# A change to a kernel

A Trainium2 kernel in Tile for eight cores. Each change is traced through the code before it is run; then its result is given, and at the end why.

## The inputs

From the reference program:

~~~python
kernel_name = 'mk_sandwich_d1_jaxref_r8_c51f67'
~~~

The reference program's inputs, by name, type and shape, before any split over the cores:

~~~text
L0_attn_hidden_states: bfloat16 [1, 1024, 256]
L0_attn_q_a_w: bfloat16 [192, 256]
L0_attn_q_a_ln_w: bfloat16 [192]
L0_attn_q_b_w: bfloat16 [3072, 192]
L0_attn_kv_a_w: bfloat16 [1088, 256]
L0_attn_kv_a_ln_w: bfloat16 [64]
L0_attn_kv_b_w: bfloat16 [4096, 64]
L0_attn_o_w: bfloat16 [256, 2048]
L0_attn_sp_q_w: bfloat16 [256, 256]
L0_attn_sp_k_w: bfloat16 [256, 256]
L0_attn_sp_v_w: bfloat16 [256, 256]
L0_attn_sp_o_w: bfloat16 [256, 256]
L0_attn_gate_w: bfloat16 [2, 256]
L0_attn_gate_b: bfloat16 [2]
L0_ffn_up_kernel: bfloat16 [256, 1024]
L0_ffn_up_bias: bfloat16 [1024]
L0_ffn_down_kernel: bfloat16 [1024, 256]
L0_ffn_down_bias: bfloat16 [256]
~~~

## The kernel

This version passes the check below.

~~~python
import numpy as np
import ml_dtypes
from concourse import bass, mybir
BF = mybir.dt.bfloat16
F32 = mybir.dt.float32
I32 = mybir.dt.int32
ACT = mybir.ActivationFunctionType
OP = mybir.AluOpType
AX = mybir.AxisListType
ROWS = ("core_a", "core_b", "hbm")
GROUPS = [list(range(8))]
SC_MAIN = 192.0 ** -0.5
SC_PAT = 0.25
L_MIN, L_MAX = 1e-25, 1e25
def input_shard_spec():
    return {
        "L0_attn_hidden_states": (None, ROWS, None),
        "L0_attn_q_b_w": (ROWS, None),
        "L0_attn_kv_b_w": (ROWS, None),
        "L0_attn_o_w": (None, ROWS),
        "L0_attn_sp_q_w": (ROWS, None),
        "L0_attn_sp_k_w": (ROWS, None),
        "L0_attn_sp_v_w": (ROWS, None),
        "L0_ffn_up_kernel": (None, ROWS),
        "L0_ffn_down_kernel": (ROWS, None),
    }
def _rope_tables():
    inv = 1.0 / 10000.0 ** (np.arange(0, 64, 2, dtype=np.float32) / 64)
    ang = np.outer(inv, np.arange(1024, dtype=np.float32)).astype(np.float32)
    ang = np.tile(ang, (4, 1)).reshape(128, 2, 512)
    sign = np.where(np.arange(128) % 64 < 32, -1.0, 1.0)[:, None, None]
    return np.stack([np.cos(ang), sign * np.sin(ang)], 2).astype(ml_dtypes.bfloat16)
def kernel(tc, ins, outs):
    nc = tc.nc
    rope_d = nc.inline_tensor(_rope_tables(), name="rope_tab")
    pid = nc.sync.partition_id()
    with (
        tc.sbuf_pool(name="sb", bufs=1) as sb,
        tc.sbuf_pool(name="pp", bufs=6) as pp,
        tc.sbuf_pool(name="fb", bufs=2) as fb,
        tc.psum_pool(name="ps", bufs=3) as ps,
        tc.psum_pool(name="pb", bufs=1) as pb,
        tc.psum_pool(name="pa", bufs=1) as pa,
        tc.manual_schedule(),
    ):
        _body(tc, nc, ins, outs[0], rope_d, pid, sb, pp, fb, ps, pb, pa)
def _body(tc, nc, ins, out_d, rope_d, pid, sb, pp, fb, ps, pb, pa):
    def s_tile(shape=(128, 2, 512), dt=F32):
        return ps.tile(list(shape), dt, name="s", tag="s")
    def a_tile(shape, dt):
        return pa.tile(shape, dt, name="a", tag="a")
    def b_tile(shape=(128, 512), dt=F32):
        return pb.tile(list(shape), dt, name="b", tag="b")
    def T(shape, dt, name):
        return sb.tile(shape, dt, name=name)
    qa = ins["L0_attn_q_a_w"]
    kva = ins["L0_attn_kv_a_w"]
    qb = ins["L0_attn_q_b_w"]
    x = T([128, 256], BF, "x")
    w1 = T([128, 256], BF, "w1")
    w2 = T([128, 256], BF, "w2")
    w3 = T([128, 256], BF, "w3")
    w4 = T([128, 256], BF, "w4")
    qbn = T([128, 2, 192], BF, "qbn")
    qbp = T([128, 192], BF, "qbp")
    kvb = T([128, 4, 64], BF, "kvb")
    lnq = T([128, 2], BF, "lnq")
    lnk = T([128, 1], BF, "lnk")
    gb = T([128, 2], BF, "gb")
    rope = T([128, 2, 2, 512], BF, "rope")
    wq = T([128, 512], BF, "wq")
    ow = T([128, 2, 256], BF, "ow")
    spo = T([128, 2, 256], BF, "spo")
    ubias = T([1, 1024], BF, "ubias")
    dbias = T([1, 256], BF, "dbias")
    nc.scalar.preload_act_table_set("abs_reciprocal_sqrt_and_small")
    nc.sync.dma_start(out=x[:], in_=ins["L0_attn_hidden_states"][0, :, :])
    nc.scalar.dma_start(out=w3[34:66, :], in_=ins["L0_attn_sp_q_w"][:, :])
    nc.sync.dma_start(out=w1[:], in_=qa[0:128, :])
    nc.sync.dma_start(out=w2[0:64, :], in_=qa[128:192, :])
    nc.scalar.dma_start(out=w3[66:98, :], in_=ins["L0_attn_sp_k_w"][:, :])
    nc.scalar.dma_start(out=qbn[:], in_=qb[:, :].rearrange("(h r) c -> r h c", h=2)[0:128])
    nc.sync.dma_start(out=kvb[:], in_=ins["L0_attn_kv_b_w"][:, :].rearrange("(g d) c -> d g c", g=4))
    qln = ins["L0_attn_q_a_ln_w"]
    kln = ins["L0_attn_kv_a_ln_w"]
    for hh in range(2):
        nc.sync.dma_start(out=qbp[64 * hh:64 * hh + 64, :], in_=qb[192 * hh + 128:192 * hh + 192, :])
    nc.sync.dma_start(out=gb[:], in_=ins["L0_attn_gate_b"][:].unsqueeze(0).broadcast_to([128, 2]))
    nc.sync.dma_start(out=lnk[0:64, :], in_=kln[:].unsqueeze(1))
    nc.sync.dma_start(out=lnk[64:128, :], in_=kln[:].unsqueeze(1))
    nc.sync.dma_start(out=w4[:], in_=kva[bass.ds(pid * 128 + 64, 128), :])
    nc.sync.dma_start(out=rope[:], in_=rope_d[:, :, :, :])
    idt = T([128, 128], BF, "idt")
    ident = idt[:]
    nc.gpsimd.memset(ident, 0.0)
    nc.gpsimd.affine_select(out=ident, in_=ident, compare_op=OP.not_equal, fill=1.0, base=0,
                            pattern=[[-1, 128]], channel_multiplier=1)
    nc.gpsimd.dma_start(out=w2[64:128, :], in_=kva[0:64, :])
    nc.gpsimd.dma_start(out=w3[2:34, :], in_=ins["L0_attn_sp_v_w"][:, :])
    nc.gpsimd.dma_start(out=w3[0:2, :], in_=ins["L0_attn_gate_w"][:, :])
    nc.gpsimd.dma_start(out=lnq[0:64, 1:2], in_=qln[128:192].unsqueeze(1))
    nc.gpsimd.dma_start(out=lnq[:, 0:1], in_=qln[0:128].unsqueeze(1))
    zt = T([128, 512], BF, "zt")
    nc.vector.memset(zt[:], 0.0)
    def warm(t, k, n=256):
        for _ in range(k):
            nc.tensor.matmul(t, lhsT=zt[:, 0:128], rhs=zt[:, 0:n], start=True, stop=True, skip_group_check=True)
    ones = T([1, 128], BF, "ones")
    eps5 = T([128, 1], F32, "eps5")
    eps6 = T([128, 1], F32, "eps6")
    vown = T([128, 72], BF, "vown")
    PQ = T([128, 1024], BF, "PQ")
    PK = T([128, 1024], BF, "PK")
    wTp = T([128, 2, 256], BF, "wTp")
    pv = T([128, 8, 2, 17], BF, "pv")
    nc.vector.memset(eps5[:], 1e-5)
    nc.vector.memset(eps6[:], 1e-6)
    nc.vector.memset(ones[:], 1.0)
    nc.vector.memset(wTp[:], 0.0)
    nc.vector.memset(pv[:, :, :, 16:17], 1.0)
    onesb = T([128, 1], BF, "onesb")
    nc.vector.memset(onesb[:], 1.0)
    nc.vector.memset(vown[:, 64:72], 0.0)
    nc.vector.memset(vown[:, 64:66], 1.0)
    hT_all = T([128, 8, 2, 128], BF, "hT_all")
    hqT_all = T([128, 8, 2, 128], BF, "hqT_all")
    V = T([128, 8, 72], BF, "V")
    K0 = T([128, 8, 128], BF, "K0")
    K1 = T([128, 8, 128], BF, "K1")
    wovd = T([128, 8, 2, 256], BF, "wovd")
    upq_all = T([128, 8, 2, 128], BF, "upq_all")
    dnq_all = T([128, 8, 256], BF, "dnq_all")
    rc0 = T([128, 8, 64], BF, "rc0")
    rc1 = T([128, 8, 64], BF, "rc1")
    rcp = T([128, 8, 32], BF, "rcp")
    fl_all = T([128, 8, 16], BF, "fl_all")
    res_all = T([128, 8, 256], BF, "res_all")
    cc_ctx = tc.collective(replica_groups=GROUPS, shared_outs=[hT_all[:], hqT_all[:], V[:], K0[64:128], K1[0:64],
                           wovd[:], upq_all[:], dnq_all[:], rc0[:], rc1[:], rcp[:], res_all[:], fl_all[:]], sems=13)
    with cc_ctx as cc:
        sems = list(cc.sems)
        def send(dst, src, pat, sem, rearr=False):
            kw = {"rearrange" if rearr else "repeat": pat}
            return cc.remote_dma_broadcast_einops(dst, src, remote_sem=sem, **kw)
        def stats(src, name):
            st = T([128, 6], F32, name + "st")
            mv = T([128, 2], F32, name + "mv")
            rs = T([128, 1], F32, name + "rs")
            nc.vector.bn_stats(out=st[:], in_=src)
            nc.vector.bn_aggr(out=mv[:], in_=st[:])
            nc.scalar.activation(out=rs[:], in_=mv[:, 1:2], func=ACT.Abs_reciprocal_sqrt, bias=eps5[:])
            nc.scalar.preload_act_table_set("natural_log_exp_and_others")
            return mv, rs
        mv, rs = stats(x[:], "l0")
        h = T([128, 256], BF, "h")
        for c in range(2):
            cs = slice(128 * c, 128 * c + 128)
            nc.vector.tensor_scalar(out=h[:, cs], in0=x[:, cs], scalar1=mv[:, 0:1], scalar2=rs[:], op0=OP.subtract, op1=OP.mult)
        wT = T([128, 2, 354], BF, "wT")
        tw = b_tile((128, 2, 512), BF)
        dz = s_tile()
        m1 = s_tile()
        warm(dz[:, 0, :], 6, 512)
        for c in range(2):
            nc.tensor.transpose(tw[:, c, 0:128], w1[:, 128 * c:128 * c + 128], ident)
        hT = T([128, 2, 128], BF, "hT")
        ht_ps = a_tile([128, 128], BF)
        nc.tensor.transpose(ht_ps[:], h[:, 0:128], ident)
        nc.tensor.matmul(dz[:, 1, 0:128], lhsT=h[:, 128:256], rhs=ident, start=True, stop=True)
        nc.vector.tensor_copy(hT[:, 0, :], ht_ps[:])
        nc.vector.tensor_copy(hT[:, 1, :], dz[:, 1, 0:128])
        tw3 = a_tile([128, 2, 98], BF)
        for c in range(2):
            nc.tensor.transpose(tw3[:, c, :], w3[0:98, 128 * c:128 * c + 128], ident[0:98, 0:98])
        for c in range(2):
            nc.tensor.transpose(tw[:, c, 128:256], w2[:, 128 * c:128 * c + 128], ident)
        i0 = [send(hT_all[:, :, c, :], hT[:, c, :], "R p n -> S p R n", sems[12 * c]) for c in range(2)]
        lnqf = T([128, 1], F32, "lnqf")
        nc.scalar.copy(wT[:, :, 256:290], tw3[:, :, 0:34])
        wv = wTp[:].rearrange("p c (k r h d) -> p c k r h d", k=2, r=2, h=2)
        for k in range(2):
            for r in range(2):
                nc.scalar.copy(wv[:, :, k, r, :, 0:16], tw3[:, :, 34 + 32 * k:66 + 32 * k].rearrange("p c (h d) -> p c h d", h=2))
        nc.vector.tensor_copy(wT[:, :, 0:256], tw[:, :, 0:256])
        nc.vector.tensor_copy(lnqf[:], lnq[:, 0:1])
        nat = a_tile([128, 512], F32)
        warm(dz[:, 0, :], 2, 512)
        for c in range(2):
            nc.tensor.matmul(nat[:, 0:258], lhsT=hT[:, c, :], rhs=wT[:, c, 0:258], start=(c == 0), stop=(c == 1))
        for c, n in ((0, 128), (1, 64)):
            cs = slice(128 * c, 128 * c + n)
            for col, wd, l, r in ((0, 64, qbp[:, cs], ident[:, 0:64]), (64, 64, qbn[:, 0, cs], kvb[:, 0, :]),
                                  (128, 64, qbn[:, 1, cs], kvb[:, 2, :]), (192, 64, qbp[:, cs], ident[:, 64:128])):
                nc.tensor.matmul(m1[0:n, c, col:col + wd], lhsT=l, rhs=r, start=(col == 0), stop=True, skip_group_check=True)
        mw = T([128, 2, 256], BF, "mw")
        nc.vector.memset(mw[64:128, 1, :], 0.0)
        nc.vector.tensor_scalar(out=mw[:, 0, :], in0=m1[:, 0, 0:256], scalar1=lnqf[:], scalar2=None, op0=OP.mult)
        nc.vector.tensor_scalar(out=mw[0:64, 1, :], in0=m1[0:64, 1, 0:256], scalar1=lnq[0:64, 1:2], scalar2=None, op0=OP.mult)
        ss = T([128, 2], F32, "ss")
        junk = T([128, 192], BF, "junk")
        rr = T([128, 2], F32, "rr")
        gt = T([128, 6], F32, "gt")
        nc.scalar.activation(out=junk[:], in_=nat[:, 0:192], func=ACT.Square, scale=192.0 ** -0.5, accum_out=ss[:, 0:1])
        nc.scalar.activation(out=junk[:, 0:64], in_=nat[:, 192:256], func=ACT.Square, scale=0.125, accum_out=ss[:, 1:2])
        nc.scalar.activation(out=rr[:], in_=ss[:], func=ACT.Ln, bias=eps6[:])
        nc.scalar.activation(out=rr[:], in_=rr[:], func=ACT.Exp, scale=-0.5)
        def proj(dst, wtile, cols, src, g):
            for c in range(2):
                nc.tensor.matmul(dst, lhsT=wtile[:, c, cols], rhs=src[:, 4 * g:4 * g + 4, c, :], start=(c == 0), stop=(c == 1))
        def half(g):
            return slice(512 * g, 512 * g + 512)
        pqt = s_tile()[:, 0, :]
        pkt = s_tile()[:, 0, :]
        for c in range(2):
            cc.wait_inc(sems[12 * c], i0[c], acquire=[hT_all[:, :, c, :]])
            for q, t in enumerate((pqt, pkt)):
                nc.tensor.matmul(t, lhsT=wTp[:, c, 128 * q:128 * q + 128], rhs=hT_all[:, 0:4, c, :], start=(c == 0), stop=(c == 1))
        nc.scalar.copy(PQ[:, half(0)], pqt)
        hq = T([128, 256], BF, "hq")
        hqT = T([128, 2, 128], BF, "hqT")
        cT = T([128, 128], BF, "cT")
        cdup = T([128, 2, 64], BF, "cdup")
        nc.vector.tensor_scalar(out=hq[:], in0=h[:], scalar1=rr[:, 0:1], scalar2=None, op0=OP.mult)
        nc.vector.tensor_copy(PK[:, 0:256], pkt[:, 0:256])
        nc.vector.tensor_scalar(out=cdup[:], in0=nat[:, 192:256].unsqueeze(1).broadcast_to([128, 2, 64]), scalar1=rr[:, 1:2],
                                scalar2=None, op0=OP.mult)
        nc.vector.tensor_tensor(out=gt[:, 0:2], in0=nat[:, 256:258], in1=gb[:], op=OP.add)
        nc.vector.tensor_copy(PK[:, 256:512], pkt[:, 256:512])
        Wq = T([128, 2, 256], BF, "Wq")
        m2 = b_tile((128, 2, 256), F32)
        for f in range(2):
            for c, ww in enumerate((w1, w2)):
                nc.tensor.matmul(m2[:, f, :], lhsT=ww[:, 128 * f:128 * f + 128], rhs=mw[:, c, :], start=(f == 0 and c == 0),
                                 stop=(c == 1), skip_group_check=True)
        Q0 = T([128, 1024], BF, "Q0")
        Q1 = T([128, 1024], BF, "Q1")
        owT = T([128, 2, 256], BF, "owT")
        spoT = T([128, 2, 256], BF, "spoT")
        G = T([128, 8, 2], F32, "G")
        ctx = T([128, 2, 8, 64], BF, "ctx")
        ctp = T([128, 8, 32], BF, "ctp")
        wk = T([128, 2, 128], BF, "wk")
        RA = {}
        def bg_hq():
            hqct = a_tile([128, 3, 128], BF)
            for c in range(2):
                nc.tensor.transpose(hqct[:, c, :], hq[:, 128 * c:128 * c + 128], ident)
            nc.tensor.transpose(hqct[:, 2, :], cdup[:].rearrange("p a b -> p (a b)"), ident)
            nc.vector.tensor_copy(hqT[:], hqct[:, 0:2, :])
            RA["i1"] = send(hqT_all[:], hqT[:], "R p c n -> S p R c n", sems[1])
            nc.vector.tensor_scalar(out=cT[:], in0=hqct[:, 2, :], scalar1=lnk[:], scalar2=None, op0=OP.mult)
            i = send(K0[64:128], cT[64:128, :], "R p n -> S p R n", sems[2])
            i += send(K1[0:64], cT[0:64, :], "R p n -> S p R n", sems[2])
            RA["i2"] = i
        def bg_pk1():
            t = s_tile()
            proj(t[:, 0, :], wTp, slice(128, 256), hT_all, 1)
            for c in range(2):
                nc.tensor.matmul(t[:, 1, 128 * c:128 * c + 128], lhsT=w4[:, 128 * c:128 * c + 128], rhs=ident, start=(c == 0),
                                 stop=True, skip_group_check=True)
            nc.vector.tensor_copy(PK[:, half(1)], t[:, 0, :])
            bg_Wq()
            nc.vector.tensor_copy(wk[:], t[:, 1, 0:256].rearrange("p (c n) -> p c n", c=2))
        def bg_Wq():
            nc.vector.tensor_copy(Wq[:], m2[:])
        def bg_pq1():
            t = b_tile()
            proj(t[:], wTp, slice(0, 128), hT_all, 1)
            nc.vector.tensor_copy(PQ[:, half(1)], t[:])
        def bg_pv():
            pvt = a_tile([128, 8, 2, 16], F32)
            for r in range(8):
                for c in range(2):
                    nc.tensor.matmul(pvt[:, r], lhsT=hT_all[:, r, c, :], rhs=wT[:, c, 258:290], start=(r == 0 and c == 0),
                                     stop=(c == 1), skip_group_check=True)
            nc.vector.tensor_copy(pv[:, :, :, 0:16], pvt[:])
        def rot_load(dst, src, p0, n):
            for a in range(p0, p0 + n, 64):
                nc.sync.dma_start(out=dst[a:a + 32, :], in_=src[a + 32:a + 64, :])
                (nc.gpsimd if n > 64 else nc.sync).dma_start(out=dst[a + 32:a + 64, :], in_=src[a:a + 32, :])
        def bg_k(g):
            t = b_tile()
            proj(t[:], wk, slice(0, 128), hT_all, g)
            ra, rb = RA["k", g] = T([128, 512], BF, f"rak{g}"), T([128, 512], BF, f"rbk{g}")
            nc.vector.tensor_copy(ra[:], t[:])
            rot_load(rb, ra, 0, 128)
        def fin_k(g, part):
            ra, rb = RA["k", g]
            if part == 0:
                nc.gpsimd.tensor_tensor(out=ra[:], in0=ra[:], in1=rope[:, g, 0, :], op=OP.mult)
                nc.gpsimd.tensor_tensor(out=rb[:], in0=rb[:], in1=rope[:, g, 1, :], op=OP.mult)
                return
            for b, K in enumerate((K0, K1)):
                rs_ = slice(64 * b, 64 * b + 64)
                nc.vector.tensor_tensor(out=K[rs_, 4 * g:4 * g + 4, :].rearrange("p a b -> p (a b)"), in0=ra[rs_, :], in1=rb[rs_, :],
                                        op=OP.add)
        QB = (Q0, Q1)
        def bg_q(g, j):
            t = b_tile()
            proj(t[:], Wq, slice(128 * j, 128 * j + 128), hqT_all, g)
            if j == 0:
                RA["q", g] = T([128, 512], BF, f"rbq{g}")
            nc.vector.tensor_copy(QB[j][:, half(g)], t[:])
            rot_load(RA["q", g], QB[j][:, half(g)], 64 * j, 64)
        def fin_q(g, part):
            rb = RA["q", g]
            eng = nc.gpsimd if part else nc.vector
            Q = QB[part]
            rs_ = slice(64 * part, 64 * part + 64)
            eng.tensor_tensor(out=rb[rs_, :], in0=rb[rs_, :], in1=rope[rs_, g, 1, :], op=OP.mult)
            eng.tensor_tensor(out=Q[rs_, half(g)], in0=Q[rs_, half(g)], in1=rope[rs_, g, 0, :], op=OP.mult)
            eng.tensor_tensor(out=Q[rs_, half(g)], in0=Q[rs_, half(g)], in1=rb[rs_, :], op=OP.add)
        def bg_gate():
            nc.vector.tensor_copy(vown[:, 0:64], cdup[:, 0, :])
            nc.vector.tensor_tensor(out=gt[:, 2:3], in0=gt[:, 1:2], in1=gt[:, 0:1], op=OP.subtract)
            nc.vector.tensor_tensor(out=gt[:, 3:4], in0=gt[:, 0:1], in1=gt[:, 1:2], op=OP.subtract)
            nc.scalar.activation(out=gt[:, 2:4], in_=gt[:, 2:4], func=ACT.Exp)
        xc = T([128, 256], F32, "xc")
        vxe = T([128, 1], F32, "vxe")
        def bg_gate2():
            nc.gpsimd.tensor_scalar(out=vxe[:], in0=mv[:, 1:2], scalar1=1e-5, scalar2=None, op0=OP.add)
            nc.gpsimd.tensor_scalar(out=xc[:], in0=x[:], scalar1=mv[:, 0:1], scalar2=None, op0=OP.subtract)
            nc.vector.tensor_scalar(out=gt[:, 2:4], in0=gt[:, 2:4], scalar1=1.0, scalar2=None, op0=OP.add)
            nc.vector.reciprocal(gt[:, 0:2], gt[:, 2:4])
            nc.vector.tensor_copy(vown[:, 66:68], gt[:, 0:2])
            nc.vector.tensor_tensor(out=vown[:, 68:70], in0=gt[:, 0:2], in1=vown[:, 66:68], op=OP.subtract)
        def bg_bgloads():
            nc.sync.dma_start(out=wq[:, 0:256].rearrange("p (c n) -> p c n", c=2),
                              in_=ins["L0_ffn_up_kernel"][:, :].rearrange("(c p) n -> p c n", p=128))
            nc.sync.dma_start(out=wq[:, 256:512], in_=ins["L0_ffn_down_kernel"][:, :])
            nc.sync.dma_start(out=ow[:], in_=ins["L0_attn_o_w"][:, :].rearrange("(c p) n -> p c n", p=128))
            nc.sync.dma_start(out=spo[:], in_=ins["L0_attn_sp_o_w"][:, :].rearrange("(c p) n -> p c n", p=128))
            nc.sync.dma_start(out=ubias[:], in_=ins["L0_ffn_up_bias"][:].unsqueeze(0))
            nc.sync.dma_start(out=dbias[:], in_=ins["L0_ffn_down_bias"][:].unsqueeze(0))
        def bg_owT(src, dst):
            t = a_tile([128, 2, 256], BF)
            for c in range(2):
                for d in range(2):
                    nc.tensor.transpose(t[:, d, 128 * c:128 * c + 128], src[:, c, 128 * d:128 * d + 128], ident)
            nc.vector.tensor_copy(dst[:], t[:])
        wov = T([128, 2, 256], BF, "wov")
        wsum = T([128, 2, 2], F32, "wsum")
        def centre(w, k):
            p = nc.gpsimd if k else nc.vector
            nc.vector.tensor_reduce(out=wsum[:, k, :], in_=w[:], axis=AX.X, op=OP.add)
            p.tensor_scalar(out=wsum[:, k, :], in0=wsum[:, k, :], scalar1=1.0 / 256, scalar2=None, op0=OP.mult)
            for d in range(2):
                p.tensor_scalar(out=w[:, d, :], in0=w[:, d, :], scalar1=wsum[:, k, d:d + 1], scalar2=None, op0=OP.subtract)
        def bg_wov():
            t = b_tile((128, 2, 256), F32)
            for hd in range(2):
                for d in range(2):
                    nc.tensor.matmul(t[64 * d:64 * d + 64, hd, :], lhsT=kvb[:, 2 * hd + 1, :], rhs=owT[:, hd, :],
                                     start=(hd == 0), stop=True, skip_group_check=True)
            nc.vector.tensor_scalar(out=wov[:], in0=t[:], scalar1=lnk[:], scalar2=None, op0=OP.mult)
        wt = T([128, 16, 32], BF, "wt")
        am = T([128, 16], F32, "am")
        iv = T([128, 16], F32, "iv")
        xq = T([128, 16, 32], F32, "xq")
        c2 = T([128, 16, 32], F32, "c2")
        c4 = T([128, 16, 32], F32, "c4")
        wqq = T([128, 512], BF, "wqq")
        def bg_quant():
            v = p = nc.vector
            yield v.transpose(wt[:].rearrange("p a b -> p (a b)"), wq[:])
            yield v.tensor_reduce(out=am[:], in_=wt[:], axis=AX.X, op=OP.max, apply_absolute_value=True)
            v.tensor_scalar(out=am[:], in0=am[:], scalar1=1e-30, scalar2=None, op0=OP.max)
            v.tensor_scalar(out=am[:].bitcast(I32), in0=am[:].bitcast(I32), scalar1=0x7F800000, scalar2=None, op0=OP.bitwise_and)
            v.reciprocal(iv[:], am[:])
            v.tensor_scalar(out=iv[:], in0=iv[:], scalar1=4.0 * (1.0 + 2.0 ** -10), scalar2=None, op0=OP.mult)
            yield v.tensor_scalar(out=am[:], in0=am[:], scalar1=0.25, scalar2=None, op0=OP.mult)
            yield p.tensor_tensor(out=xq[:], in0=wt[:], in1=iv[:].unsqueeze(2).broadcast_to([128, 16, 32]), op=OP.mult)
            yield v.tensor_scalar(out=xq[:], in0=xq[:], scalar1=6.0, scalar2=-6.0, op0=OP.min, op1=OP.max)
            yield v.tensor_scalar(out=c2[:].bitcast(I32), in0=xq[:].bitcast(I32), scalar1=0x7F800000, scalar2=None, op0=OP.bitwise_and)
            yield v.tensor_scalar(out=c2[:], in0=c2[:], scalar1=1.0, scalar2=None, op0=OP.max)
            yield v.scalar_tensor_tensor(out=c4[:], in0=c2[:], scalar=1.5 * 2.0 ** 22, in1=xq[:], op0=OP.mult, op1=OP.add)
            yield v.scalar_tensor_tensor(out=xq[:], in0=c2[:], scalar=-1.5 * 2.0 ** 22, in1=c4[:], op0=OP.mult, op1=OP.add)
            yield v.tensor_tensor(out=wt[:], in0=xq[:], in1=am[:].unsqueeze(2).broadcast_to([128, 16, 32]), op=OP.mult)
            yield v.transpose(wqq[:], wt[:].rearrange("p a b -> p (a b)"))
        def pstats(src, name):
            st = T([128, 6], F32, name + "st")
            mv = T([128, 2], F32, name + "mv")
            rs = T([128, 1], F32, name + "rs")
            nc.vector.bn_stats(out=st[:], in_=src)
            nc.vector.bn_aggr(out=mv[:], in_=st[:])
            nc.scalar.activation(out=rs[:], in_=mv[:, 1:2], func=ACT.Abs_reciprocal_sqrt, bias=eps5[:])
            return mv, rs
        def post(at, sfx, hook=lambda: None):
            v = nc.vector
            v1, rs1, rs2, cv, t1 = (T([128, 1], F32, n + sfx) for n in ("v1", "rs1", "rs2", "cv", "t1"))
            jk = T([128, 256], BF, "jk" + sfx)
            jq = T([128, 256], BF, "jq" + sfx)
            y1 = T([128, 256], F32, "y1" + sfx)
            nc.scalar.activation(out=jq[:], in_=at, func=ACT.Square, scale=1.0 / 16, accum_out=v1[:])
            v.scalar_tensor_tensor(out=jk[:], in0=at, scalar=2.0 / 256, in1=xc[:], op0=OP.mult, op1=OP.mult, accum_out=cv[:])
            nc.scalar.activation(out=rs1[:], in_=v1[:], func=ACT.Abs_reciprocal_sqrt, bias=eps5[:])
            nc.scalar.activation(out=t1[:], in_=v1[:], func=ACT.Identity, scale=rs1[:], bias=cv[:])
            nc.scalar.activation(out=rs2[:], in_=t1[:], func=ACT.Abs_reciprocal_sqrt, scale=rs1[:], bias=vxe[:])
            nc.scalar.preload_act_table_set("gelu_apprx_tanh_and_others")
            v.scalar_tensor_tensor(out=y1[:], in0=at, scalar=rs1[:], in1=x[:], op0=OP.mult, op1=OP.add)
            h2 = T([128, 256], BF, "h2" + sfx)
            h2T = T([128, 2, 128], BF, "h2T" + sfx)
            v.tensor_scalar(out=h2[:], in0=y1[:], scalar1=mv[:, 0:1], scalar2=rs2[:], op0=OP.subtract, op1=OP.mult)
            FS = ((0, 3), (3, 6), (6, 8))
            ups = [s_tile((128, 4, 128)) for _ in FS]
            for (f0, f1), up in zip(FS, ups):
                for f in range(f0, f1):
                    nc.tensor.matmul(up[:, f - f0, :], lhsT=ubias[:, 128 * f:128 * f + 128], rhs=ones[:], start=(f == f0),
                                     stop=False, skip_group_check=True)
            warm(b_tile()[:], 5, 512)
            h2_ps = b_tile((128, 2, 128), BF)
            dn = a_tile([128, 512], F32)
            dno = dn[:, 0:256]
            for c in range(2):
                nc.tensor.transpose(h2_ps[:, c, :], h2[:, 128 * c:128 * c + 128], ident)
            v.tensor_copy(h2T[:], h2_ps[:])
            nc.tensor.matmul(dno, lhsT=ones[:], rhs=dbias[:], start=True, stop=False)
            gT = T([128, 8, 128], BF, "gT" + sfx)
            for (f0, f1), up in zip(FS, ups):
                for f in range(f0, f1):
                    for c in range(2):
                        nc.tensor.matmul(up[:, f - f0, :], lhsT=upq_all[:, f, c, :], rhs=h2T[:, c, :], start=False,
                                         stop=(c == 1), skip_group_check=True)
                nc.scalar.activation(out=gT[:, f0:f1, :], in_=up[:, 0:f1 - f0, :], func=ACT.Gelu_apprx_tanh)
            nc.scalar.preload_act_table_set("abs_reciprocal_sqrt_and_small")
            hook()
            for f in range(8):
                nc.tensor.matmul(dno, lhsT=gT[:, f, :], rhs=dnq_all[:, f, :], start=False, stop=(f == 7))
            mv3, rs3 = pstats(dno, "l3" + sfx)
            e3 = T([128, 256], F32, "e3" + sfx)
            res = T([128, 256], BF, "res" + sfx)
            v.tensor_scalar(out=e3[:], in0=dno, scalar1=mv3[:, 0:1], scalar2=None, op0=OP.subtract)
            v.scalar_tensor_tensor(out=res[:], in0=e3[:], scalar=rs3[:], in1=y1[:], op0=OP.mult, op1=OP.add)
            return res
        K0f = K0[:].rearrange("p a b -> p (a b)")
        K1f = K1[:].rearrange("p a b -> p (a b)")
        P = lambda g: [("p", g, b, kp) for kp in range(4) for b in range(2)]
        M = lambda g, b: [("m", g, b, kp) for kp in range(4)]
        steps = P(0) + P(1) + M(0, 0) + M(1, 0) + M(0, 1) + M(1, 1)
        accs = {}
        used = set()
        def s_mm(sts):
            ts = [s_tile() for _ in sts]
            for t, (kind, g, b, kp) in zip(ts, sts):
                for j in range(2):
                    kk, qq = ((K0f, Q0[:]), (K1f, Q1[:]))[b] if kind == "m" else (PK[:], PQ[:])
                    rg = slice(0, 128) if kind == "m" else slice(64 * j + 32 * b, 64 * j + 32 * b + 32)
                    kt = 2 * kp + j
                    nc.tensor.matmul(t[:, j, :], lhsT=kk[rg, 128 * kt:128 * kt + 128], rhs=qq[rg, half(g)], start=True, stop=True)
            ps_ = []
            for t, st in zip(ts, sts):
                p = pp.tile([128, 2, 512], BF, name="p", tag="p")
                nc.scalar.activation(out=p[:], in_=t[:], func=ACT.Exp, scale=(SC_PAT if st[0] == "p" else SC_MAIN))
                ps_.append(p)
            return ps_
        def acc_of(kind, g, b):
            key = ("p",) if kind == "p" else (g, b)
            if key not in accs:
                accs[key] = b_tile() if kind == "m" and g == 0 else a_tile([128, 512], F32)
            return key, accs[key]
        def pv_mm(st, p):
            kind, g, b, kp = st
            key, acc = acc_of(kind, g, b)
            for j in range(2):
                kt = 2 * kp + j
                for qt in range(4):
                    if kind == "m":
                        o = acc[:, 65 * qt:65 * qt + 65]
                        v = V[:, kt, 0:65]
                    else:
                        o = acc[:, 136 * b + 68 * g + 17 * qt:136 * b + 68 * g + 17 * qt + 17]
                        v = pv[:, kt, b, :]
                    nc.tensor.matmul(o, lhsT=p[:, j, 128 * qt:128 * qt + 128], rhs=v, start=(key not in used),
                                     stop=(kt == 7), skip_group_check=True)
                    used.add(key)
        RL = T([128, 6, 8], F32, "RL")
        rlg = T([128, 6, 8], F32, "rlg")
        nc.vector.memset(RL[:, 0:4, 4:8], 1.0)
        def fin_p():
            a = accs[("p",)][:, 0:272].rearrange("p (b q c) -> p b q c", b=2, c=17)
            rl, rg = (t[:, 4:6, :] for t in (RL, rlg))
            nc.vector.reciprocal(rl, a[:, :, :, 16])
            nc.vector.tensor_tensor(out=rg, in0=rl, in1=G[:, :, 1].unsqueeze(1).broadcast_to([128, 2, 8]), op=OP.mult)
            nc.vector.tensor_tensor(out=ctp[:].rearrange("p q (b c) -> p b q c", b=2), in0=a[:, :, :, 0:16],
                                    in1=rg.unsqueeze(3).broadcast_to([128, 2, 8, 16]), op=OP.mult)
        def fin_m(g, b):
            a = accs[(g, b)][:, 0:260].rearrange("p (q c) -> p q c", c=65)
            rl, rg = (t[:, 2 * g + b, 0:4] for t in (RL, rlg))
            nc.vector.reciprocal(rl, a[:, :, 64])
            nc.vector.tensor_tensor(out=rg, in0=rl, in1=G[:, 4 * g:4 * g + 4, 0], op=OP.mult)
            nc.vector.tensor_tensor(out=ctx[:, b, 4 * g:4 * g + 4, :], in0=a[:, :, 0:64],
                                    in1=rg.unsqueeze(2).broadcast_to([128, 4, 64]), op=OP.mult)
        qz = bg_quant()
        def quant(n):
            for _ in range(n):
                next(qz, None)
        fl = T([128, 4], F32, "fl")
        flb = T([128, 16], BF, "flb")
        fcol = T([128, 1], BF, "fcol")
        flag = T([1, 1], I32, "flag")
        def flag_send():
            v = nc.vector
            r = RL[:].rearrange("p a b -> p (a b)")
            v.tensor_reduce(out=fl[:, 0:1], in_=r, axis=AX.X, op=OP.max)
            v.tensor_reduce(out=fl[:, 1:2], in_=r, axis=AX.X, op=OP.min)
            v.tensor_scalar(out=fl[:, 0:1], in0=fl[:, 0:1], scalar1=1.0 / L_MIN, scalar2=None, op0=OP.is_le)
            v.scalar_tensor_tensor(out=fl[:, 2:3], in0=fl[:, 1:2], scalar=1.0 / L_MAX, in1=fl[:, 0:1], op0=OP.is_ge, op1=OP.mult)
            v.tensor_scalar(out=flb[:], in0=fl[:, 2:3].broadcast_to([128, 16]), scalar1=-1.0, scalar2=1.0, op0=OP.mult, op1=OP.add)
            i = send(fl_all[:], flb[:], "R p n -> S p R n", sems[10])
            cc.wait_inc(sems[10], i, acquire=[fl_all[:]])
        def flag_reduce():
            nc.vector.tensor_reduce(out=fcol[:], in_=fl_all[:, :, 0], axis=AX.X, op=OP.max)
            t = b_tile((1, 16))
            nc.tensor.matmul(t[:, 0:1], lhsT=fcol[:], rhs=onesb[:], start=True, stop=True)
            nc.vector.tensor_copy(flag[:], t[:, 0:1])
        t3 = {}
        def pair_copy():
            w = wovd[64:128].rearrange("p (i a) b n -> p i a b n", a=2)
            nc.gpsimd.tensor_copy(w[:, :, 0], w[:, :, 1])
        cxT = T([128, 10, 128], BF, "cxT")
        def tr4(src, n, k):
            t = s_tile((128, 4, 128), BF)
            for j in range(n):
                nc.tensor.transpose(t[:, j, :], src(j), ident)
            return t
        W = {}
        def ev_p0():
            cc.wait_inc(sems[1], RA["i1"], acquire=[hqT_all[:]])
            cc.wait_inc(sems[2], RA["i2"], acquire=[K0[64:128], K1[0:64]])
        def ev_v():
            W["i3"] = send(V[:], vown[:], "R p n -> S p R n", sems[3])
        def ev_vw():
            cc.wait_inc(sems[3], W["i3"], acquire=[V[:]])
        def ev_G():
            nc.vector.tensor_tensor(out=G[:], in0=V[:, :, 66:68], in1=V[:, :, 68:70], op=OP.add)
        def ev_wov():
            i = send(wovd[:], wov[:], "R p b n -> S p R b n", sems[4])
            cc.wait_inc(sems[4], i, acquire=[wovd[:]])
        def ev_quant():
            i = send(upq_all[:], wqq[:, 0:256].rearrange("p (c n) -> p c n", c=2), "R p c n -> S p R c n", sems[5])
            i += send(dnq_all[:], wqq[:, 256:512], "R p n -> S p R n", sems[5])
            cc.wait_inc(sems[5], i, acquire=[upq_all[:], dnq_all[:]])
        def ev_ctp():
            i = send(rcp[:], ctp[:], "R p S f -> S p R f", sems[6], True)
            cc.wait_inc(sems[6], i, acquire=[rcp[:]])
        def ev_c0():
            i = send(rc0[:], ctx[:, 0], "R p S f -> S p R f", sems[7], True)
            cc.wait_inc(sems[7], i, acquire=[rc0[:]])
        def tr_p():
            t = tr4(lambda j: rcp[:, 4 * j:4 * j + 4, :].rearrange("p a b -> p (a b)"), 2, 0)
            nc.vector.tensor_copy(cxT[:, 8:10, :], t[:, 0:2, :])
        def tr_0():
            t = tr4(lambda j: rc0[:, 2 * j:2 * j + 2, :].rearrange("p a b -> p (a b)"), 4, 0)
            nc.vector.tensor_copy(cxT[:, 0:4, :], t[:])
        L = lambda f, *a: (lambda: f(*a))
        bg = {
            0: [bg_hq, bg_pk1, bg_pv, bg_bgloads, ev_p0],
            2: [bg_pq1],
            4: [L(bg_k, 0)],
            5: [bg_gate, L(quant, 1)],
            6: [L(bg_k, 1)],
            7: [L(quant, 1)],
            8: [L(bg_q, 0, 0), L(fin_k, 0, 0)],
            9: [bg_gate2, ev_v, L(quant, 1)],
            10: [L(bg_q, 1, 0), L(fin_k, 1, 0)],
            11: [L(fin_k, 0, 1), L(quant, 1)],
            12: [L(bg_q, 0, 1), L(fin_q, 0, 0)],
            13: [L(fin_k, 1, 1)],
            14: [L(bg_q, 1, 1), ev_vw, ev_G],
            15: [L(fin_q, 1, 0), L(fin_q, 0, 1)],
            17: [L(quant, 1)],
            18: [ev_ctp],
            19: [L(bg_owT, ow, owT), L(centre, owT, 0)],
            20: [L(fin_q, 1, 1), L(quant, 1)],
            22: [L(quant, 1)],
            23: [bg_wov, ev_wov],
            24: [L(quant, 1)],
            25: [ev_c0],
            26: [L(quant, 1)],
            27: [L(bg_owT, spo, spoT), pair_copy, L(centre, spoT, 1)],
            28: [L(quant, 1)],
            29: [L(quant, 1)],
            30: [L(quant, 9)],
        }
        after_pv = {
            15: [fin_p],
            19: [lambda: fin_m(0, 0)],
            23: [lambda: fin_m(1, 0)],
            27: [lambda: fin_m(0, 1)],
            31: [lambda: fin_m(1, 1)],
        }
        pend = []
        def pop():
            m, a, b = pend.pop(0)
            pv_mm(a, b)
            for f in after_pv.get(m, ()):
                f()
        n = 0
        while n < len(steps):
            m, lag = (2, 4) if steps[n][0] == "p" else (1, 2)
            pend += [(n + k, steps[n + k], p) for k, p in enumerate(s_mm(steps[n:n + m]))]
            for k in range(n, n + m):
                for _ in range(min(2, len(pend) - lag - (n + m - 1 - k))):
                    pop()
                for f in bg.get(k, ()):
                    f()
            n += m
        while pend:
            pop()
        i = send(rc1[:], ctx[:, 1], "R p S f -> S p R f", sems[8], True)
        nc.scalar.preload_act_table_set("abs_reciprocal_sqrt_and_small")
        att = a_tile([128, 512], F32)
        at = att[:, 0:256]
        tr_p()
        tr_0()
        dz2 = b_tile()
        warm(dz2[:, 0:512], 3, 512)
        for r in range(2):
            nc.tensor.matmul(at, lhsT=cxT[:, 8 + r, :], rhs=spoT[:, r, :], start=(r == 0), stop=False)
        for r in range(4):
            nc.tensor.matmul(at, lhsT=cxT[:, r, :], rhs=wovd[:, 2 * r, 0, :], start=False, stop=False)
        cc.wait_inc(sems[8], i, acquire=[rc1[:]])
        flag_send()
        ev_quant()
        for e, eng in ((0, nc.vector.tensor_copy), (1, nc.scalar.copy)):
            t1 = tr4(lambda j: rc1[:, 4 * e + 2 * j:4 * e + 2 * j + 2, :].rearrange("p a b -> p (a b)"), 2, 0)
            eng(cxT[:, 4 + 2 * e:6 + 2 * e, :], t1[:, 0:2, :])
        for r in range(4):
            nc.tensor.matmul(at, lhsT=cxT[:, 4 + r, :], rhs=wovd[:, 2 * r, 1, :], start=False, stop=(r == 3))
        res = post(at, "", flag_reduce)
        for k in range(2):
            rows = slice(64 * k, 64 * k + 64)
            i = send(res_all[rows], res[rows, :], "R p n -> S p R n", sems[9 + 2 * k])
            cc.wait_inc(sems[9 + 2 * k], i, acquire=[res_all[rows]])
            nc.sync.dma_start(out=out_d[0, :, :].rearrange("(r p) d -> p r d", p=128)[rows], in_=res_all[rows])
    bad = nc.values_load(flag[0:1, 0:1], min_val=0, max_val=1024)
    with tc.If(bad > 0):
        for hd in range(4):
            b, pat = hd % 2, hd >= 2
            kk, qq = (PK[32 * b:32 * b + 32], PQ[32 * b:32 * b + 32]) if pat else ((K0f, Q0[:]), (K1f, Q1[:]))[b]
            sc = SC_PAT if pat else SC_MAIN
            w = 17 if pat else 65
            for qt in range(8):
                nm_ = f"{hd}{qt}"
                t = s_tile()
                for j in range(2):
                    nc.tensor.matmul(t[:, j, :], lhsT=qq[:, 128 * qt:128 * qt + 128], rhs=kk[:, 512 * j:512 * j + 512], start=True, stop=True)
                mx = fb.tile([128, 2], F32, name="mx", tag="mx")
                nc.vector.tensor_reduce(out=mx[:, 0:1], in_=t[:], axis=AX.XY, op=OP.max)
                nc.vector.tensor_scalar(out=mx[:, 1:2], in0=mx[:, 0:1], scalar1=-sc, scalar2=None, op0=OP.mult)
                p = fb.tile([128, 1024], BF, name="fp", tag="fp")
                nc.scalar.activation(out=p[:].rearrange("p (a b) -> p a b", a=2), in_=t[:], func=ACT.Exp, bias=mx[:, 1:2], scale=sc)
                tp = b_tile((128, 8, 128), BF)
                for kt in range(8):
                    nc.tensor.transpose(tp[:, kt, :], p[:, 128 * kt:128 * kt + 128], ident)
                pT = fb.tile([128, 8, 128], BF, name="fpT", tag="fpT")
                nc.vector.tensor_copy(pT[:], tp[:])
                o = a_tile([128, 512], F32)
                for kt in range(8):
                    nc.tensor.matmul(o[:, 0:w], lhsT=pT[:, kt, :], rhs=pv[:, kt, b, :] if pat else V[:, kt, 0:65],
                                     start=(kt == 0), stop=(kt == 7))
                rl = fb.tile([128, 2], F32, name="frl", tag="frl")
                nc.vector.reciprocal(rl[:, 0:1], o[:, w - 1:w])
                nc.vector.tensor_tensor(out=rl[:, 1:2], in0=rl[:, 0:1], in1=G[:, qt, 1 if pat else 0:2 if pat else 1], op=OP.mult)
                dst = ctp[:, qt, 16 * b:16 * b + 16] if pat else ctx[:, b, qt, :]
                nc.vector.tensor_scalar(out=dst, in0=o[:, 0:w - 1], scalar1=rl[:, 1:2], scalar2=None, op0=OP.mult)
        with tc.collective(replica_groups=GROUPS, shared_outs=[rc0[:], rc1[:], rcp[:], res_all[:]], sems=2) as cc:
            sems = list(cc.sems)
            i = send(rcp[:], ctp[:], "R p S f -> S p R f", sems[0], True)
            i += send(rc0[:], ctx[:, 0], "R p S f -> S p R f", sems[0], True)
            i += send(rc1[:], ctx[:, 1], "R p S f -> S p R f", sems[0], True)
            cc.wait_inc(sems[0], i, acquire=[rcp[:], rc0[:], rc1[:]])
            for src, n, c0, k in ((rcp, 2, 8, 4), (rc0, 4, 0, 2), (rc1, 4, 4, 2)):
                t = tr4(lambda j: src[:, k * j:k * j + k, :].rearrange("p a b -> p (a b)"), n, 0)
                nc.vector.tensor_copy(cxT[:, c0:c0 + n, :], t[:, 0:n, :])
            nc.scalar.preload_act_table_set("abs_reciprocal_sqrt_and_small")
            att = a_tile([128, 512], F32)
            at = att[:, 0:256]
            for r in range(10):
                rhs = spoT[:, r - 8, :] if r >= 8 else wovd[:, 2 * (r % 4), r // 4, :]
                nc.tensor.matmul(at, lhsT=cxT[:, r, :], rhs=rhs, start=(r == 0), stop=(r == 9))
            res = post(at, "f")
            i = send(res_all[:], res[:], "R p n -> S p R n", sems[1])
            cc.wait_inc(sems[1], i, acquire=[res_all[:]])
        nc.sync.dma_start(out=out_d[0, :, :].rearrange("(r p) d -> p r d", p=128), in_=res_all[:])
~~~

## The check

Each version is built for the chip and then run in the instruction-level simulator with its race detector on. The run must end, and the outputs must be finite and agree with the reference within bounds. A version can fail by a data race, a semaphore race, a deadlock, NaN or inf, wrong values, a read of memory that it has not written, or a refusal by the build. The simulator fills memory that was never written with NaN and refuses most reads of bytes that still belong to an earlier tile. Tile gives a tile its slot at its first write; tiles of one tag take their slots in the order in which the code first writes them, while other ready work may be reordered; a deadlock over slots is found when the kernel is built.

## Change 1, to the kernel above

~~~diff
--- before.py
+++ after.py
@@ -83,8 +83,7 @@
     nc.sync.dma_start(out=kvb[:], in_=ins["L0_attn_kv_b_w"][:, :].rearrange("(g d) c -> d g c", g=4))
     qln = ins["L0_attn_q_a_ln_w"]
     kln = ins["L0_attn_kv_a_ln_w"]
-    for hh in range(2):
-        nc.sync.dma_start(out=qbp[64 * hh:64 * hh + 64, :], in_=qb[192 * hh + 128:192 * hh + 192, :])
+    nc.sync.dma_start(out=qbp[:].rearrange("(h r) c -> h r c", h=2), in_=qb[:, :].rearrange("(h r) c -> h r c", h=2)[:, 128:192, :])
     nc.sync.dma_start(out=gb[:], in_=ins["L0_attn_gate_b"][:].unsqueeze(0).broadcast_to([128, 2]))
     nc.sync.dma_start(out=lnk[0:64, :], in_=kln[:].unsqueeze(1))
     nc.sync.dma_start(out=lnk[64:128, :], in_=kln[:].unsqueeze(1))
@@ -99,7 +98,6 @@
     nc.gpsimd.dma_start(out=w3[2:34, :], in_=ins["L0_attn_sp_v_w"][:, :])
     nc.gpsimd.dma_start(out=w3[0:2, :], in_=ins["L0_attn_gate_w"][:, :])
     nc.gpsimd.dma_start(out=lnq[0:64, 1:2], in_=qln[128:192].unsqueeze(1))
-    nc.gpsimd.dma_start(out=lnq[:, 0:1], in_=qln[0:128].unsqueeze(1))
     zt = T([128, 512], BF, "zt")
     nc.vector.memset(zt[:], 0.0)
     def warm(t, k, n=256):
@@ -136,7 +134,7 @@
     fl_all = T([128, 8, 16], BF, "fl_all")
     res_all = T([128, 8, 256], BF, "res_all")
     cc_ctx = tc.collective(replica_groups=GROUPS, shared_outs=[hT_all[:], hqT_all[:], V[:], K0[64:128], K1[0:64],
-                           wovd[:], upq_all[:], dnq_all[:], rc0[:], rc1[:], rcp[:], res_all[:], fl_all[:]], sems=13)
+                           wovd[:], upq_all[:], dnq_all[:], rc0[:], rc1[:], rcp[:], res_all[:], fl_all[:]], sems=15)
     with cc_ctx as cc:
         sems = list(cc.sems)
         def send(dst, src, pat, sem, rearr=False):
@@ -151,6 +149,7 @@
             nc.scalar.activation(out=rs[:], in_=mv[:, 1:2], func=ACT.Abs_reciprocal_sqrt, bias=eps5[:])
             nc.scalar.preload_act_table_set("natural_log_exp_and_others")
             return mv, rs
+        nc.gpsimd.dma_start(out=lnq[:, 0:1], in_=qln[0:128].unsqueeze(1))
         mv, rs = stats(x[:], "l0")
         h = T([128, 256], BF, "h")
         for c in range(2):
@@ -401,7 +400,7 @@
             h2 = T([128, 256], BF, "h2" + sfx)
             h2T = T([128, 2, 128], BF, "h2T" + sfx)
             v.tensor_scalar(out=h2[:], in0=y1[:], scalar1=mv[:, 0:1], scalar2=rs2[:], op0=OP.subtract, op1=OP.mult)
-            FS = ((0, 3), (3, 6), (6, 8))
+            FS = ((0, 2), (2, 5), (5, 8))
             ups = [s_tile((128, 4, 128)) for _ in FS]
             for (f0, f1), up in zip(FS, ups):
                 for f in range(f0, f1):
@@ -423,9 +422,9 @@
                                          stop=(c == 1), skip_group_check=True)
                 nc.scalar.activation(out=gT[:, f0:f1, :], in_=up[:, 0:f1 - f0, :], func=ACT.Gelu_apprx_tanh)
             nc.scalar.preload_act_table_set("abs_reciprocal_sqrt_and_small")
-            hook()
             for f in range(8):
                 nc.tensor.matmul(dno, lhsT=gT[:, f, :], rhs=dnq_all[:, f, :], start=False, stop=(f == 7))
+            hook()
             mv3, rs3 = pstats(dno, "l3" + sfx)
             e3 = T([128, 256], F32, "e3" + sfx)
             res = T([128, 256], BF, "res" + sfx)
@@ -628,11 +627,11 @@
         for r in range(4):
             nc.tensor.matmul(at, lhsT=cxT[:, 4 + r, :], rhs=wovd[:, 2 * r, 1, :], start=False, stop=(r == 3))
         res = post(at, "", flag_reduce)
-        for k in range(2):
-            rows = slice(64 * k, 64 * k + 64)
-            i = send(res_all[rows], res[rows, :], "R p n -> S p R n", sems[9 + 2 * k])
-            cc.wait_inc(sems[9 + 2 * k], i, acquire=[res_all[rows]])
-            nc.sync.dma_start(out=out_d[0, :, :].rearrange("(r p) d -> p r d", p=128)[rows], in_=res_all[rows])
+        rr_ = [slice(32 * k, 32 * k + 32) for k in range(4)]
+        i = [send(res_all[rows], res[rows, :], "R p n -> S p R n", sems[(9, 11, 13, 14)[k]]) for k, rows in enumerate(rr_)]
+        for k, rows in enumerate(rr_):
+            cc.wait_inc(sems[(9, 11, 13, 14)[k]], i[k], acquire=[res_all[rows]])
+            (nc.scalar if k % 2 else nc.sync).dma_start(out=out_d[0, :, :].rearrange("(r p) d -> p r d", p=128)[rows], in_=res_all[rows])
     bad = nc.values_load(flag[0:1, 0:1], min_val=0, max_val=1024)
     with tc.If(bad > 0):
         for hd in range(4):
~~~

### Trace

1. The hunks, in order.
   - Two `qbp` loads on the sync queue become one. The destination is `qbp[:].rearrange("(h r) c -> h r c", h=2)`, and the source is rows 128:192 of each half of `qb`.
   - The load of `lnq[:, 0:1]` leaves the early gpsimd group and moves inside the collective, just before `stats`.
   - `sems=13` becomes `sems=15`.
   - `FS` becomes (0,2),(2,5),(5,8). It governs the three tag-"s" PSUM tiles and the slices of `gT`.
   - `hook()` moves below the down-projection matmuls. It touches tag "b", `fcol` and `flag`.
   - The final exchange goes from two 64-partition parts to four 32-partition parts on semaphores 9, 11, 13 and 14. All sends come before any wait, and output DMAs alternate between sync and scalar.

2. The source of the `qbp` load. `qb` has 384 rows per core, which follows from the old index `192 * hh + 192` with hh=1. `"(h r) c -> h r c", h=2` gives r=192, and `[:, 128:192, :]` selects rows 128..191 and 320..383. The old loop read the same rows. Shape is (2, 64, 192). The destination is 128 = 2 x 64 rows by 192 columns, so shapes agree and both sides are bf16.

3. The destination of that load. The tile `qbp = T([128, 192], BF, "qbp")` has partitions as its leading dim. After the rearrange, dim 0 is h with count 2 and a step of 64 partitions. Dim 1 is r with count 64 and a step of one partition, and dim 2 is c. Does a later dim that steps whole partitions reach other partitions in a DMA? The Trainium skill's DMA page says it does not. Under its rules for kernel authors, an SBUF-side pattern whose non-leading dim steps whole partitions builds and runs but mis-addresses. The DGE takes the partition from dim 0 only and applies later steps inside that partition's row.
   - For h=0, r=0 the write lands in partition 0, columns 0..191, which is right.
   - For h=0, r=1 the step of one row, 192 elements or 384 bytes, runs along partition 0 past the end of `qbp`.
   - For h=0, r=32 it is 12288 bytes past the start, and for r=63 it is 24192 bytes past, still in partition 0.
   - h=1 does the same in partition 64.
   The exemption on that page is a destination walked through a DGE shape register, and no printed line uses one. Could h and r be merged to one dim of 128 rows? On the destination alone they are contiguous, 64 rows then 64 rows. On the source, h steps 192 rows while r covers only 64, so the source dims do not merge, and the DMA keeps the two dims if both sides retain one shape. Whether the builder splits or merges the dims separately per side is not in the printed lines.

4. Readers of `qbp`. The m1 loop uses `lhsT=qbp[:, cs]` with `rhs=ident[:, 0:64]` and with `ident[:, 64:128]`. Both contract over all 128 partitions. Under step 3's addressing only partitions 0 and 64 have their `qbp` row written. Partitions 1..63 and 65..127 have no other writer in the kernel, because the old loop is removed. A matmul against the identity would read them never written, and even zeros in `ident` do not mask a NaN fill. From `m1` the data flows to `mw`, then `m2`, then `Wq`, then `Q0` and `Q1`.

5. Side damage. The same 24 KB of overrun in partitions 0 and 64 falls on whatever is placed after `qbp`; the tiles declared after it include `kvb` (512 bytes), `lnq`, `gb`, `rope` (4096 bytes) and `wq`. The exact addresses are not printed. That would be wrong data or an unordered write as well, but it has the same cause as step 4.

6. The moved `lnq` load. Its readers are `nc.vector.tensor_copy(lnqf[:], lnq[:, 0:1])` and `lnqf` in the `mw` scale. Both come later in program order than the new position before `stats`. The column 1 load stays where it was and serves `lnq[0:64, 1:2]`. Tile adds the dependency on the DMA, and the gpsimd queue issues it before the `i0` sends, which do not depend on it. This closes at the copy.

7. `sems=15` gives indices 0..14. The new uses are 13 and 14. Elsewhere in this collective, 0, 1..8, 10 and 12 are used, plus 9 and 11 for the result. Each of the four result semaphores has one send and one wait, so no increment can satisfy another's wait. The second collective rebinds `sems` to its own two.

8. `FS`. Each `up` is (128, 4, 128) F32, 2048 bytes, one bank. The group widths are 2, 3 and 3, so the index `f - f0` is at most 2. Bias matmuls set `start=(f == f0)` once per tile, so the bank's bits are cleared once. Later columns find the bits clear and overwrite, then the up matmuls add. The activation reads `up[:, 0:f1 - f0, :]` into `gT[:, f0:f1, :]`, and 2+3+3=8 covers all f. Three "s" tiles fit bufs=3.

9. `hook()` after the down matmuls. `flag_reduce` takes the single "b" slot. Its previous holder is `h2_ps`, whose last read is `v.tensor_copy(h2T[:], h2_ps[:])`, long issued. On PE the flag matmul follows the `dno` group, in another bank from the "a" tile. On the vector engine the order is the `fcol` reduce, the flag copy, then `bn_stats` of `dno`. The flag matmul waits on `fcol`, and the copy waits on that matmul. No wait points backwards, so there is no cycle. `fl_all` was acquired in `flag_send`, before `post`. `flag` is written before `nc.values_load`. The fallback call `post(at, "f")` uses the empty hook.

10. The result exchange. `rr_` gives 0:32, 32:64, 64:96 and 96:128, and the list `i` is indexed by k before being rebound in the fallback. Four sends are outstanding at once, together 128 partitions by 256 columns, equal to one full `res` send. They read only `res`, write disjoint rows of `res_all`, and each output DMA follows the wait whose `acquire` names exactly its rows. Sync and scalar output DMAs write disjoint rows of `out_d`. The name `rr_` differs from `rr`. Scalar-queue DMAs are plain copies without a cast. Could the fallback overwrite `res_all` early? It writes the same tile and `out_d` region through a tracked dependency, and the second collective declares `res_all` shared. No hazard appears in the printed lines.

11. Weighing. Steps 6 to 10 close. The one place left is step 3, where the destination walks partitions in its second dim. By the stated addressing, 126 rows of `qbp` are never written and the m1 matmuls read them at the start of the kernel, before any result could be compared. A flat reading of the pattern, or a merge of the dims by the builder, would make it equal to the old pair of loads; a refusal of the pattern is the other alternative. Resting on the stated addressing, the forecast is a read of unwritten memory at the `qbp` matmuls, with real doubt because the simulator's treatment of that pattern is not shown.

Verdict before the run: it reads memory that it has not written, or goes out of bounds (chance of passing: 42 in 100).

### Result

The version read memory that it had not written, or went out of bounds.

~~~text
concourse.bass_interp.WorkerFailure: Worker process crashed during simulation: 1 (exit code 1), 2 (exit code 1), 3 (exit code 1), 4 (exit code 1), 5 (exit code 1), 6 (exit code 1), 7 (exit code 1), 8 (exit code 1)
Worker 1 raised ValueError: qbp_122: access pattern [[12288, 2], [1, 12288]] at element offset 0, with 2-byte elements, spans bytes [0, 24576) of each partition, counted from the tensor's first byte there, but the tensor's bytes there are [0, 384). On trn2 a run past the end does not wrap into the next partition: it lands on whatever is allocated after the tensor in the same one. Keep the access inside the tensor, or allocate one tensor that covers the whole range
(The other workers' errors are in this exception's `raised`, and on stderr.)
~~~

## Trying a fix

Step 3 of the trace found this: the `qbp_122` pattern `[[12288, 2], [1, 12288]]` is h, then 64 x 192 elements merged, or 24576 bytes against the row's 384. Two loads, each with partitions in dim 0, would cure this; no other SBUF operand of the change has this slip.

~~~diff
--- before.py
+++ after.py
@@ -84,5 +84,6 @@
     qln = ins["L0_attn_q_a_ln_w"]
     kln = ins["L0_attn_kv_a_ln_w"]
-    nc.sync.dma_start(out=qbp[:].rearrange("(h r) c -> h r c", h=2), in_=qb[:, :].rearrange("(h r) c -> h r c", h=2)[:, 128:192, :])
+    for hh in range(2):
+        nc.sync.dma_start(out=qbp[64 * hh:64 * hh + 64, :], in_=qb[192 * hh + 128:192 * hh + 192, :])
     nc.sync.dma_start(out=gb[:], in_=ins["L0_attn_gate_b"][:].unsqueeze(0).broadcast_to([128, 2]))
     nc.sync.dma_start(out=lnk[0:64, :], in_=kln[:].unsqueeze(1))
~~~

Each load now covers 64 partitions of `qbp` through dim 0 and 192 elements along the row, so all 128 rows are written before the `m1` matmuls. The first run stopped early, so a second fault could still show in the four 32-partition sends, the 15 semaphores, the moved `lnq` load or the later `hook()`. Steps 6 to 10 give no reason for one, which leaves a modest risk. Chance of passing: 88 in 100.

The patched version passed the check.

The run confirms that the two sliced `qbp` loads cure the fault and that the other hunks pass together with them; none was tested alone, and the patched version was not run on a chip. The patch gives up the single `qbp` DMA, one part of the change, and adds no wait. The printed lines show no other place to mend.

## Why change 1 failed

The rule that decides the case is in the Trainium skill's DMA page: a DMA takes the SBUF partition from dim 0 alone, and later steps run along that partition's row. Before the change, each pass of the `hh` loop sliced 64 rows of `qbp`, so dim 0 of each load was its partitions.

A chip would be harmed too: the same page records, as measured on trn2, that such a DMA builds, runs and puts the data in unrelated SBUF bytes. This kernel itself was not run there.

The trace in hindsight. The forecast was right, and step 3 decided it: its last row starts at 24192 bytes and is 384 bytes long, which gives the length that was reported. The report is the out-of-bounds access of the DMA itself, not the unwritten `qbp` rows of steps 4 and 11, whose matmul read no run shows. Neither way out that step 11 left open, a flat reading or a merge of `h` with `r` into 128 rows, came about; the printed pattern merges `r` with `c` inside a partition and keeps `h` apart. The result settles the doubt over how the simulator treats the pattern. Step 5's overwritten neighbours rested on unprinted addresses. The patched version keeps the changes of steps 6 to 10, including the `lnq[:, 0:1]` load where change 1 put it, and no second fault showed.

To carry over. When two DMAs into partition halves are merged through a rearranged SBUF tile, check that every partition is reached by dim 0 of the SBUF-side pattern; a later dim that steps whole rows runs past the tile inside one partition.
